# A change to a kernel

A Trainium2 kernel in raw Bass. Each change is traced through the code before it is run; then its result is given, and at the end why.

## The inputs

The reference program's inputs, by name, type and shape:

~~~text
x: float32 [32, 32, 256]
cond_2048: float32 [32, 256]
L0_cond_coupling: float32 [256, 256]
L0_cond_bias: float32 [256]
L0_ffn_router_w: float32 [256, 32]
L0_ffn_w_gate: float32 [32, 256, 96]
L0_ffn_w_up: float32 [32, 256, 96]
L0_ffn_w_down: float32 [32, 96, 256]
L0_ffn_ws_gate: float32 [256, 512]
L0_ffn_ws_up: float32 [256, 512]
L0_ffn_ws_down: float32 [512, 256]
~~~

## The kernel

This version passes the check below. Parts that the changes do not touch are left out, as marked.

~~~python
import concourse.bass as bass
from concourse import mybir
from contextlib import ExitStack
F32 = mybir.dt.float32
F16 = mybir.dt.float16
ALU = mybir.AluOpType
ACT = mybir.ActivationFunctionType
P = 128
B, T, H = 32, 32, 256
E, I, SI, TOPK = 32, 96, 512, 4
NH = H // P
SPC = P // B
NC = T // SPC
SW = NH * B
GT = 4
GC = GT * P
NG = (E * I + SI) // GC
NGR = E * I // GC
UW = 8 * I
NU = E // 8 + 1
NCONV = 3 * NH * NU
HID = NG * GC
STG = 4 * SPC
DT, EPS, ALPHA, BETA, CLAMP = 0.01, 0.08, 0.7, 0.8, 20.0
CQ = [DT / 2, DT / 2, DT, DT / 6]
CP = [v * EPS for v in CQ]
CPSUM = [DT / 6 * EPS * w for w in (1, 2, 2, 1)]
PSHIFT = ALPHA / BETA
WSCALE = 16.0
CSCALE = 1.0 / WSCALE / 16.0
LOW = -1.0e30
HIGH = 1.0e30
def build(nc, x, cond, coupling, bias, router_w, w_gate, w_up, w_down, ws_gate, ws_up, ws_down, out):
    ctx = ExitStack()
    with ctx:
        def sb(name, shape, dt=F32):
            return ctx.enter_context(nc.sbuf_tensor(name, shape, dt))
        def pb(name, shape, dt=F32):
            return ctx.enter_context(nc.psum_tensor(name, shape, dt))
        def sem(name):
            return ctx.enter_context(nc.semaphore(name))
# ... lines 42 to 44 left out
        bias_row = sb("bias_row", [NH, P])
        bias_dt = sb("bias_dt", [P, NH])
# ... lines 47 to 50 left out
        router = sb("router", [P, NH, E])
        identf = sb("identf", [P, P])
        ident16 = sb("ident16", [P, P], F16)
        q_new = sb("q_new", [P, NH, SPC, B])
        q_raw = sb("q_raw", [P, NH, B])
# ... lines 56 to 63 left out
        sq = sb("sq", [P, NH, B])
        cubic = sb("cubic", [P, NH, B])
        base = sb("base", [P, NH, B])
        base3 = sb("base3", [P, NH, B])
        qdp = sb("qdp", [P, 4, NH, B])
        qd_half = sb("qd_half", [P, NH, B])
        qd_full = sb("qd_full", [P, NH, B])
        dq = sb("dq", [P, 3, NH, B])
        dsum = sb("dsum", [P, 4, NH, B])
        slope = sb("slope", [P, NH, B])
        pk = sb("pk", [P, 4, NH, B])
        pacc = sb("pacc", [P, 4, NH, B])
        stage_g = sb("stage_g", [P, 2, NH, UW])
        stage_u = sb("stage_u", [P, 2, NH, UW])
        stage_d = sb("stage_d", [P, 2, UW // P, H])
        wg_hi = sb("wg_hi", [P, NH, HID], F16)
        wg_lo = sb("wg_lo", [P, NH, HID], F16)
        wu_hi = sb("wu_hi", [P, NH, HID], F16)
        wu_lo = sb("wu_lo", [P, NH, HID], F16)
        wd = sb("wd", [P, HID // P, 2, H], F16)
        silu = sb("silu", [P, 2, GC])
        hid = sb("hid", [P, NG, GC])
        hid_hi = sb("hid_hi", [P, NG, GC], F16)
        hid_lo = sb("hid_lo", [P, NG, GC], F16)
# ... lines 88 to 99 left out
        comb = sb("comb", [P, E])
        part = sb("part", [P, H])
        ps_gate = [pb(f"ps_gate{i}", [P, GC]) for i in range(2)]
        ps_up = [pb(f"ps_up{i}", [P, GC]) for i in range(2)]
        ps_hidT = pb("ps_hidT", [P, 2 * GT, P], F16)
        ps_out = pb("ps_out", [P, 2 * H])
        ps_scan = pb("ps_scan", [P, GC])
        ps_misc = pb("ps_misc", [P, GC])
        ps_logit = ps_misc[:, 0:E]
        ps_coupled = ps_scan[:, 0:SW].rearrange("p (n b) -> p n b", n=NH)
        cond_in, bias_in, coup_in, router_in = sem("cond_in"), sem("bias_in"), sem("coup_in"), sem("router_in")
        x0_in, x_in = sem("x0_in"), sem("x_in")
        w_in = [[sem(f"w{kind}_in{u}") for kind in "gud"] for u in range(NU)]
        zeroed, ident_ok, consts_ok = sem("zeroed"), sem("ident_ok"), sem("consts_ok")
        coup_mm, coup_hi_ok, coup_lo_ok, cond_mm, bias_mm = (
            sem("coup_mm"), sem("coup_hi_ok"), sem("coup_lo_ok"), sem("cond_mm"), sem("bias_mm"))
        bias_ok, xT_mm, drive_ok = sem("bias_ok"), sem("xT_mm"), sem("drive_ok")
        drive_now_ok = sem("drive_now_ok")
        w_hi_ok, w_lo_ok = sem("w_hi_ok"), sem("w_lo_ok")
        y_ok, p_ok, coupled = sem("y_ok"), sem("p_ok"), sem("coupled")
        th_hi_ok, th_ok, th_lo_ok = sem("th_hi_ok"), sem("th_ok"), sem("th_lo_ok")
        sq_ok, qd_ok, dq_ok, dsum_ok = sem("sq_ok"), sem("qd_ok"), sem("dq_ok"), sem("dsum_ok")
        qdp_pool, qdp_ok = sem("qdp_pool"), sem("qdp_ok")
        slope_ok, cubic_ok, base_ok, base3_ok, pacc_ok, raw_ok = (
            sem("slope_ok"), sem("cubic_ok"), sem("base_ok"), sem("base3_ok"), sem("pacc_ok"),
            sem("raw_ok"))
        qhi_ok, qlo_ok, tok_ok = sem("qhi_ok"), sem("qlo_ok"), sem("tok_ok")
        gate_mm, up_mm, hidT_mm, down_mm = sem("gate_mm"), sem("up_mm"), sem("hidT_mm"), sem("down_mm")
        silu_ok, hid_ok, hhi_ok, hlo_ok, hidT_ok = (
            sem("silu_ok"), sem("hid_ok"), sem("hhi_ok"), sem("hlo_ok"), sem("hidT_ok"))
        logit_mm, logit_ok, half_ok, tz_ok = sem("logit_mm"), sem("logit_ok"), sem("half_ok"), sem("tz_ok")
        route_step = sem("route_step")
        part_ok, res_ok, out_sent = sem("part_ok"), sem("res_ok"), sem("out_sent")
        def first(c):
            return isinstance(c, int) and c == 0
        def arg(s, k):
            return q_new[:, :, (s - 1) % SPC, :] if k == 0 else y[:, k - 1, :, :]
        def pieces_for(g):
            return 3 * NH * min(NU, ((g + 1) * GC - 1) // UW + 1)
# ... lines 139 to 147 left out
        PIECES_0 = [[i] for i in range(STG)]
        PIECES_1 = [[STG + i] if STG + i < NCONV else [] for i in range(STG)]
        NO_PIECES = [[]] * STG
        def ps_xT(c, n):
            bank = (ps_gate[1], ps_up[0], ps_up[1], ps_out)[c % 4]
            return bank[:, n * P:(n + 1) * P]
        TURN_LAG, DOWN_LAG = 3, 5
        BLOCK = 3 * H * GT + 2 * 3 * NH * GC + 2 * GT * P
        def slot_at(b, columns):
            return (b * BLOCK + columns) * STG // (NG * BLOCK)
        MATRIX = [[] for _ in range(2 * STG)]
# ... lines 159 to 175 left out
        def after(kind, g):
            return max(i for i, units in enumerate(MATRIX) if any(u[:2] == (kind, g) for u in units)) + 1
        def segments(g):
            out, unit, end = [], g * GC, (g + 1) * GC
            while unit < end:
                e = unit // I
                stop = min(end, (e + 1) * I if e < E else unit + GC // 4)
                out.append((e if e < E else None, unit - g * GC, stop - g * GC))
                unit = stop
            return out
        VECTOR, SCALAR = ([[] for _ in range(2 * STG)] for _ in range(2))
        vector_load, scalar_load = [0] * STG, [0] * STG
        vector_load[1] = vector_load[2] = 400
        VECTOR_ROOM, SCALAR_ROOM = 1180, 1060
        def place(table, load, room, item, columns, slot):
            while load[slot % STG] + columns > room:
                slot += 1
            load[slot % STG] += columns
            table[slot].append(item)
            return slot
        at = after("down", NG - 1)
        for j in range(2):
            at = place(VECTOR, vector_load, VECTOR_ROOM, ("finish", 0, j), H + 60, at)
        for g in range(NG):
            at = place(SCALAR, scalar_load, SCALAR_ROOM, ("silu", g, 0), GC, after("gate", g))
            at = max(at, after("up", g))
            for j, (_, a, b) in enumerate(segments(g)):
                at = place(VECTOR, vector_load, VECTOR_ROOM, ("product", g, j), b - a + 100, at)
            at = place(SCALAR, scalar_load, SCALAR_ROOM, ("high", g, 0), GC, at + 1)
            for j in range(2):
                at = place(VECTOR, vector_load, VECTOR_ROOM, ("low", g, j), GC // 2 + 60, at + 1 - j)
            assert at < min(i for i, u in enumerate(MATRIX) if ("turn", g, 0) in u) + 1, (g, at)
            at = after("turn", g)
            for j in range(2):
                at = place(SCALAR, scalar_load, SCALAR_ROOM, ("turned", g, j), GC, at)
# ... lines 211 to 247 left out
        def _(pool):
# ... lines 249 to 254 left out
            def sums(c, s, k):
# ... lines 256 to 259 left out
                def tanh_low():
                    pool.wait_ge(th_ok, n + 1)
                    tt(th_lo[:, :, :], th[:, :, :], th_hi[:, :, :], sub).then_inc(th_lo_ok, 1)
                pool.wait_ge(y_ok, n + 1)
                if k == 0:
                    if s == 0:
                        pool.wait_ge(drive_now_ok, c + 1)
                    tt(qd_half[:, :, :], q, d, add).then_inc(qd_ok, 1)
                    tanh_low()
                    pool.wait_ge(qd_ok, 2 * done + 1)
                    pool.wait_ge(p_ok, n + 1)
                    tt(qdp[:, 0, :, :], qd_half[:, :, :], pk[:, 0, :, :], sub).then_inc(qdp_pool, 1)
                    tt(qd_full[:, :, :], qd_half[:, :, :], d, add).then_inc(qd_ok, 1)
                    return
                if k == 1:
                    pool.wait_ge(p_ok, n + 1)
                    tt(qdp[:, 1, :, :], qd_half[:, :, :], pk[:, 1, :, :], sub).then_inc(qdp_pool, 1)
                    tanh_low()
                    tt(dq[:, 0, :, :], arg(s, k), q, sub).then_inc(dq_ok, 1)
                    pool.wait_ge(dq_ok, 3 * done + 1)
                    tt(dsum[:, 0, :, :], dq[:, 0, :, :], d, add).then_inc(dsum_ok, 1)
                    return
                tt(dq[:, k - 1, :, :], arg(s, k), q, sub).then_inc(dq_ok, 1)
                tanh_low()
                pool.wait_ge(dq_ok, 3 * done + k)
                for i in (1, 2) if k == 2 else (3,):
                    pool.wait_ge(dsum_ok, 4 * done + i)
                    tt(dsum[:, i, :, :], dsum[:, i - 1, :, :], dq[:, k - 1, :, :], add).then_inc(dsum_ok, 1)
            def q_low(c, s):
                n = c * SPC + s + 1
                pool.wait_ge(y_ok, 4 * n + 1)
                pool.wait_ge(qhi_ok, n)
                if s == 0 and not first(c):
                    pool.wait_ge(tok_ok, 2 * c)
                nc.gpsimd.tensor_tensor(q_lo[:, :, s, :], q_new[:, :, s, :], q_hi[:, :, s, :], ALU.subtract)\
                    .then_inc(qlo_ok, 1)
            def chunk(c):
                for s in range(SPC):
                    for k in range(4):
                        sums(c, s, k)
                        if k == 0 and s > 0:
                            q_low(c, s - 1)
                q_low(c, SPC - 1)
# ... lines 303 to 307 left out
        def _(act):
            act.wait_ge(coup_mm, 1)
            nc.scalar.activation(coup_hi[:, :, :], ps_gate[0][:, :].rearrange("p (n m) -> p n m", n=NH), ACT.Copy,
                                 scale=WSCALE).then_inc(coup_hi_ok, 1)
            act.wait_ge(bias_mm, 1)
            nc.scalar.activation(bias_dt[:, :], ps_misc[:, 0:NH], ACT.Copy, scale=DT / 2, bias=-PSHIFT * DT / 2)\
                .then_inc(bias_ok, 1)
            act.wait_ge(bias_ok, 1)
            def drive_of(c):
                act.wait_ge(xT_mm, c + 1)
                for n in range(NH):
                    nc.scalar.activation(drive[:, c, n, :, :], ps_xT(c, n).rearrange("p (s b) -> p s b", b=B),
                                         ACT.Identity, scale=DT / 2, bias=bias_dt[:, n:n + 1]).then_inc(drive_ok, 1)
            def tanh(c, s, k):
                act.wait_ge(y_ok, c * STG + 4 * s + k + 1)
                nc.scalar.activation(th_hi[:, :, :], arg(s, k), ACT.Tanh).then_inc(th_hi_ok, 1)
                nc.scalar.activation(th[:, :, :], arg(s, k), ACT.Tanh).then_inc(th_ok, 1)
                nc.scalar.activation(sq[:, :, :], arg(s, k), ACT.Square).then_inc(sq_ok, 1)
            def q_high(c, s):
                act.wait_ge(y_ok, 4 * (c * SPC + s + 1) + 1)
                if s == 0 and not first(c):
                    act.wait_ge(tok_ok, 2 * c)
                nc.scalar.activation(q_hi[:, :, s, :], q_new[:, :, s, :], ACT.Copy).then_inc(qhi_ok, 1)
            def split_high(piece):
                u, kind, n = piece // (3 * NH), piece // NH % 3, piece % NH
                if n == 0:
                    act.wait_ge(w_in[u][kind], 16 if kind == 2 else 16 * NH)
                src, hi, _ = weight_piece(u, kind, n)
                nc.scalar.activation(hi, src, ACT.Copy, scale=WSCALE).then_inc(w_hi_ok, 1)
            def silu_of(f, g):
                act.wait_ge(gate_mm, NG * f + g + 1)
                if g >= 2:
                    act.wait_ge(hid_ok, NG * f + g - 1)
                elif not first(f):
                    act.wait_ge(hid_ok, NG * f)
                nc.scalar.activation(silu[:, g % 2, :], ps_gate[g % 2][:, :], ACT.Silu, scale=1 / WSCALE)\
                    .then_inc(silu_ok, 1)
            def hidden_high(f, g):
                act.wait_ge(hid_ok, NG * f + g + 1)
                nc.scalar.activation(hid_hi[:, g, :], hid[:, g, :], ACT.Copy).then_inc(hhi_ok, 1)
            def hidden_turned(f, g, j):
                act.wait_ge(hidT_mm, NG * f + g + 1)
                half = slice(j * GT, (j + 1) * GT)
                nc.scalar.activation(hidT[:, g, half, :], ps_hidT[:, half, :], ACT.Copy).then_inc(hidT_ok, 1)
            def route_tanh(f):
                act.wait_ge(half_ok, f + 1)
                nc.scalar.activation(tz[:, :], logit[:, 0:E], ACT.Tanh, scale=0.5, bias=half_max[:, 0:1])\
                    .then_inc(tz_ok, 1)
            def ffn_work(f, items):
                for kind, g, j in items:
                    if kind == "silu":
                        silu_of(f, g)
                    elif kind == "high":
                        hidden_high(f, g)
                    else:
                        hidden_turned(f, g, j)
            def chunk(c, scan, ffn, pieces, before=True):
                for i in range(STG):
                    s, k = i // 4, i % 4
                    if scan:
                        tanh(c, s, k)
                        if k == 0 and s > 0:
                            q_high(c, s - 1)
                    if ffn and i == 2:
                        route_tanh(c - 1)
                    for piece in pieces[i]:
                        split_high(piece)
                    if scan and not ffn and i > STG - NC:
                        drive_of(i - (STG - NC))
                    if ffn and before:
                        ffn_work(c - 2, SCALAR[i + STG])
                    if ffn:
                        ffn_work(c - 1, SCALAR[i])
                if scan:
                    q_high(c, SPC - 1)
# ... lines 383 to 391 left out
        def _(dve):
            stt, tt, ts = nc.vector.scalar_tensor_tensor, nc.vector.tensor_tensor, nc.vector.tensor_scalar
            dve.wait_ge(coup_hi_ok, 1)
            stt(out=coup_lo[:, :, :], in0=ps_gate[0][:, :].rearrange("p (n m) -> p n m", n=NH), scalar=WSCALE,
                in1=coup_hi[:, :, :], op0=ALU.mult, op1=ALU.subtract).then_inc(coup_lo_ok, 1)
            dve.wait_ge(cond_mm, 1)
            c0 = ps_coupled
            nc.vector.tensor_copy(q_new[:, :, SPC - 1, :], c0).then_inc(y_ok, 1)
            ts(pk[:, 0, :, :], c0, -PSHIFT, DT / 2, ALU.add, ALU.mult).then_inc(p_ok, 1)
            def before_coupling(c, s, k):
                n, done = c * STG + 4 * s + k, c * SPC + s
                yk, q = arg(s, k), arg(s, 0)
                dve.wait_ge(y_ok, n + 1)
                dve.wait_ge(p_ok, n + 1)
                stt(out=slope[:, :, :], in0=pk[:, k, :, :], scalar=-BETA * 2 / DT, in1=yk, op0=ALU.mult, op1=ALU.add)\
                    .then_inc(slope_ok, 1)
                if k >= 2:
                    if k == 2:
                        dve.wait_ge(qd_ok, 2 * done + 2)
                    stt(out=qdp[:, k, :, :], in0=pk[:, k, :, :], scalar=-CQ[k] * 2 / DT,
                        in1=qd_full[:, :, :] if k == 2 else q, op0=ALU.mult, op1=ALU.add).then_inc(qdp_ok, 1)
                dve.wait_ge(sq_ok, n + 1)
                stt(out=cubic[:, :, :], in0=sq[:, :, :], scalar=-3.0, in1=yk, op0=ALU.add, op1=ALU.mult)\
                    .then_inc(cubic_ok, 1)
                dve.wait_ge(slope_ok, n + 1)
                if k < 3:
                    stt(out=pk[:, k + 1, :, :], in0=slope[:, :, :], scalar=CP[k] * DT / 2, in1=pk[:, 0, :, :],
                        op0=ALU.mult, op1=ALU.add).then_inc(p_ok, 1)
                if k > 0:
                    dve.wait_ge(pacc_ok, 4 * done + k)
                stt(out=pacc[:, k, :, :], in0=slope[:, :, :], scalar=CPSUM[k] * DT / 2,
                    in1=pacc[:, k - 1, :, :] if k > 0 else pk[:, 0, :, :],
                    op0=ALU.mult, op1=ALU.add).then_inc(pacc_ok, 1)
                dve.wait_ge(cubic_ok, n + 1)
                if k < 2:
                    dve.wait_ge(qdp_pool, 2 * done + k + 1)
                else:
                    dve.wait_ge(qdp_ok, 2 * done + k - 1)
                stt(out=base[:, :, :], in0=cubic[:, :, :], scalar=-CQ[k] / 3, in1=qdp[:, k, :, :],
                    op0=ALU.mult, op1=ALU.add).then_inc(base_ok, 1)
                dve.wait_ge(base_ok, n + 1)
                if k == 3:
                    dve.wait_ge(dsum_ok, 4 * (done + 1))
                    stt(out=base3[:, :, :], in0=dsum[:, 3, :, :], scalar=1 / 3, in1=base[:, :, :],
                        op0=ALU.mult, op1=ALU.add).then_inc(base3_ok, 1)
                    dve.wait_ge(pacc_ok, 4 * (done + 1))
                    ts(pk[:, 0, :, :], pacc[:, 3, :, :], (CLAMP - PSHIFT) * DT / 2, (-CLAMP - PSHIFT) * DT / 2, ALU.min, ALU.max)\
                        .then_inc(p_ok, 1)
                    dve.wait_ge(base3_ok, done + 1)
            def after_coupling(c, s, k):
                n, done = c * STG + 4 * s + k, c * SPC + s
                dve.wait_ge(coupled, n + 1)
                if k < 3:
                    stt(out=y[:, k, :, :], in0=ps_coupled, scalar=CQ[k] / WSCALE, in1=base[:, :, :],
                        op0=ALU.mult, op1=ALU.add).then_inc(y_ok, 1)
                    return
                stt(out=q_raw[:, :, :], in0=ps_coupled, scalar=CQ[3] / WSCALE, in1=base3[:, :, :],
                    op0=ALU.mult, op1=ALU.add).then_inc(raw_ok, 1)
                dve.wait_ge(raw_ok, done + 1)
                if s == 0 and not first(c):
                    dve.wait_ge(logit_mm, c)
                ts(q_new[:, :, s, :], q_raw[:, :, :], CLAMP, -CLAMP, ALU.min, ALU.max).then_inc(y_ok, 1)
            def copy_chunk(c):
                if not first(c):
                    dve.wait_ge(up_mm, NG * c)
                dve.wait_ge(qhi_ok, SPC * (c + 1))
                nc.vector.tensor_copy(tok_hi[:, :, :], q_hi[:, :, :, :].rearrange("p n s b -> p n (s b)"))\
                    .then_inc(tok_ok, 1)
                dve.wait_ge(qlo_ok, SPC * (c + 1))
                nc.vector.tensor_copy(tok_lo[:, :, :], q_lo[:, :, :, :].rearrange("p n s b -> p n (s b)"))\
                    .then_inc(tok_ok, 1)
            def split_low(piece):
                u, kind, n = piece // (3 * NH), piece // NH % 3, piece % NH
                dve.wait_ge(w_hi_ok, piece + 1)
                src, hi, lo = weight_piece(u, kind, n)
                stt(out=lo, in0=src, scalar=WSCALE, in1=hi, op0=ALU.mult, op1=ALU.subtract).then_inc(w_lo_ok, 1)
            LINKS = 10
            def route_pick(f):
                r = LINKS * f
                dve.wait_ge(logit_mm, f + 1)
                if first(f):
                    dve.wait_ge(consts_ok, 1)
                nc.vector.tensor_copy(logit[:, 0:E], ps_logit).then_inc(route_step, 1)
                nc.vector.max(out=top8[:, :], in_=ps_logit).then_inc(route_step, 1)
                dve.wait_ge(route_step, r + 2)
                nc.vector.memset(top8[:, TOPK:8], LOW).then_inc(route_step, 1)
                dve.wait_ge(route_step, r + 3)
                ts(half_max[:, :], top8[:, 0:1], -0.5, None, ALU.mult).then_inc(half_ok, 1)
                nc.vector.match_replace(out=marked[:, :], in_to_replace=top8[:, :], in_values=logit[:, :],
                                        imm_value=HIGH).then_inc(route_step, 1)
            def route_weights(f):
                r = LINKS * f
                if not first(f):
                    dve.wait_ge(hid_ok, NG * f)
                dve.wait_ge(tz_ok, f + 1)
                ts(ez_den[:, :], tz[:, :], -1.0, 1.0, ALU.mult, ALU.add).then_inc(route_step, 1)
                dve.wait_ge(route_step, r + 5)
                nc.vector.reciprocal(ez_rec[:, :], ez_den[:, :]).then_inc(route_step, 1)
                dve.wait_ge(route_step, r + 6)
                stt(out=ez[:, :], in0=tz[:, :], scalar=1.0, in1=ez_rec[:, :], op0=ALU.add, op1=ALU.mult)\
                    .then_inc(route_step, 1)
                dve.wait_ge(route_step, r + 7)
                stt(out=ez_top[:, :], in0=marked[:, 0:E], scalar=HIGH, in1=ez[:, :], op0=ALU.is_ge, op1=ALU.mult,
                    accum_out=ez_sum[:, :]).then_inc(route_step, 1)
                dve.wait_ge(route_step, r + 8)
                nc.vector.reciprocal(ez_inv[:, :], ez_sum[:, :]).then_inc(route_step, 1)
                dve.wait_ge(route_step, r + 9)
                ts(comb[:, :], ez_top[:, :], ez_inv[:, 0:1], CSCALE, ALU.mult, ALU.mult).then_inc(route_step, 1)
            def hidden(f, g, j):
                if j == 0:
                    dve.wait_ge(silu_ok, NG * f + g + 1)
                    dve.wait_ge(up_mm, NG * f + g + 1)
                    if g == 0:
                        dve.wait_ge(route_step, LINKS * (f + 1))
                e, a, b = segments(g)[j]
                last = stt(out=hid[:, g, a:b], in0=ps_up[g % 2][:, a:b],
                           scalar=CSCALE if e is None else comb[:, e:e + 1], in1=silu[:, g % 2, a:b],
                           op0=ALU.mult, op1=ALU.mult)
                if j == len(segments(g)) - 1:
                    last.then_inc(hid_ok, 1)
            def hidden_low(f, g, j):
                if j == 0:
                    dve.wait_ge(hhi_ok, NG * f + g + 1)
                half = slice(j * GC // 2, (j + 1) * GC // 2)
                tt(hid_lo[:, g, half], hid[:, g, half], hid_hi[:, g, half], ALU.subtract).then_inc(hlo_ok, 1)
# ... lines 517 to 523 left out
            def ffn_work(f, items):
                for kind, g, j in items:
                    if kind == "product":
                        hidden(f, g, j)
                    elif kind == "low":
                        hidden_low(f, g, j)
                    else:
                        finish(f, j)
            def chunk(c, scan, ffn, pieces, before=True):
                if scan:
                    if isinstance(c, int):
                        dve.wait_ge(drive_ok, NH * (1 if c == 0 else NC))
                    if not first(c):
                        dve.wait_ge(dsum_ok, 4 * SPC * c)
                    nc.vector.tensor_copy(drive_now[:, :, :, :], drive[:, c, :, :, :]).then_inc(drive_now_ok, 1)
                for i in range(STG):
                    s, k = i // 4, i % 4
                    if scan:
                        before_coupling(c, s, k)
                    for piece in pieces[i]:
                        split_low(piece)
                    if ffn and before:
                        ffn_work(c - 2, VECTOR[i + STG])
                    if ffn:
                        ffn_work(c - 1, VECTOR[i])
                    if scan:
                        after_coupling(c, s, k)
                    if ffn and i == 1:
                        route_pick(c - 1)
                    if ffn and i == 2:
                        route_weights(c - 1)
                if scan:
                    copy_chunk(c)
            chunk(0, True, False, PIECES_0)
            chunk(1, True, True, PIECES_1, before=False)
            with dve.Fori(2, NC) as c:
                chunk(c, True, True, NO_PIECES)
            chunk(NC, False, True, NO_PIECES)
# ... lines 562 to 564 left out
        def _(pe):
            mm = nc.tensor.matmul
            def x_transposed(c):
                if c == 0:
                    pe.wait_ge(x0_in, 16 * SPC)
                elif c == 1:
                    pe.wait_ge(x_in, 16 * SPC)
                if c >= 4:
                    pe.wait_ge(drive_ok, NH * (c - 3))
                for n in range(NH):
                    last = nc.tensor.transpose(ps_xT(c, n), x_tok[:, c, n * P:(n + 1) * P], identf[:, :])
                last.then_inc(xT_mm, 1)
            def couple(c, s, k):
                n = c * STG + 4 * s + k
                pe.wait_ge(th_hi_ok, n + 1)
                for m in range(NH):
                    to = slice(m * P, (m + 1) * P)
                    acc = ps_scan[:, m * B:(m + 1) * B]
                    mm(acc, coup_hi[:, 0, to], th_hi[:, 0, :], start=True, stop=False)
                    mm(acc, coup_hi[:, 1, to], th_hi[:, 1, :], start=False, stop=False)
                    mm(acc, coup_lo[:, 0, to], th_hi[:, 0, :], start=False, stop=False)
                    mm(acc, coup_lo[:, 1, to], th_hi[:, 1, :], start=False, stop=False)
                    pe.wait_ge(th_lo_ok, n + 1)
                    mm(acc, coup_hi[:, 0, to], th_lo[:, 0, :], start=False, stop=False)
                    last = mm(acc, coup_hi[:, 1, to], th_lo[:, 1, :], start=False, stop=True)
                last.then_inc(coupled, 1)
            def project(ps, hi, lo, g, i):
                n, term = i // 3, i % 3
                tok, w = ((tok_hi, hi), (tok_hi, lo), (tok_lo, hi))[term]
                return mm(ps[:, :], tok[:, n, :], w[:, n, g * GC:(g + 1) * GC], start=(i == 0), stop=(i == 3 * NH - 1))
            def unit(f, kind, g, i, weights_new):
                n = NG * f + g
                if kind == "gate":
# ... lines 598 to 607 left out
                    if i == 3 * NH - 1:
                        last.then_inc(gate_mm, 1)
                elif kind == "up":
                    if i == 0:
                        if g >= 2:
                            pe.wait_ge(hid_ok, n - 1)
                        elif g == 0 and not first(f):
                            pe.wait_ge(hid_ok, n)
                    last = project(ps_up[g % 2], wu_hi, wu_lo, g, i)
                    if i == 3 * NH - 1:
                        last.then_inc(up_mm, 1)
                elif kind == "turn":
                    pe.wait_ge(hlo_ok, 2 * (n + 1))
                    if g > 0 or not first(f):
                        pe.wait_ge(hidT_ok, 2 * n)
# ... lines 623 to 626 left out
                else:
# ... lines 628 to 635 left out
                              start=False, stop=final, skip_group_check=True)
                    if i == GT - 1:
                        last.then_inc(down_mm, 1)
            def logits(f):
                for n in range(NH):
                    last = mm(ps_logit, q_new[:, n, :, :].rearrange("p s b -> p (s b)"), router[:, n, :],
                              start=(n == 0), stop=(n == NH - 1))
                last.then_inc(logit_mm, 1)
            def chunk(c, scan, ffn, weights_new=False, before=True):
                if ffn:
                    if weights_new:
                        pe.wait_ge(router_in, 16)
                        pe.wait_ge(drive_ok, NH * NC)
                    pe.wait_ge(y_ok, c * STG + 1)
                    logits(c - 1)
                for i in range(STG):
                    s, k = i // 4, i % 4
                    if scan:
                        couple(c, s, k)
                    if scan and not ffn and i > STG - NC:
                        x_transposed(i - (STG - NC))
                    if ffn and before:
                        for kind, g, j in MATRIX[i + STG]:
                            unit(c - 2, kind, g, j, False)
                    if ffn:
                        for kind, g, j in MATRIX[i]:
                            unit(c - 1, kind, g, j, weights_new)
# ... lines 663 to 670 left out
            for n in range(NH):
                last = nc.tensor.transpose(ps_scan[:, n * B:(n + 1) * B], cond_row[:, n * P:(n + 1) * P],
                                           identf[0:B, 0:B])
            last.then_inc(cond_mm, 1)
            pe.wait_ge(bias_in, 16)
            nc.tensor.transpose(ps_misc[:, 0:NH], bias_row[:, :], identf[0:NH, 0:NH]).then_inc(bias_mm, 1)
            x_transposed(0)
            pe.wait_ge(coup_lo_ok, 1)
            pe.wait_ge(p_ok, 1)
            chunk(0, True, False)
            chunk(1, True, True, weights_new=True, before=False)
            with pe.Fori(2, NC) as c:
# ... lines 683 to 687 left out
_INS = ["x", "cond_2048", "L0_cond_coupling", "L0_cond_bias", "L0_ffn_router_w", "L0_ffn_w_gate", "L0_ffn_w_up",
        "L0_ffn_w_down", "L0_ffn_ws_gate", "L0_ffn_ws_up", "L0_ffn_ws_down"]
_OUTS = [((B, T, H), "float32")]
def kernel(**inputs):
# ... lines 692 to 697 left out
    for name in _INS:
        a = _np.ascontiguousarray(inputs[name])
        arrays[f"in_{name}_dram"] = a
        args.append(nc.dram_tensor(f"in_{name}_dram", a.shape, _mybir.dt.from_np(a.dtype), kind="ExternalInput").ap())
    for i, (shape, dtype) in enumerate(_OUTS):
        dt = _mybir.dt.from_np(_np.dtype(dtype))
        args.append(nc.dram_tensor(f"out_{i}_dram", shape, dt, kind="ExternalOutput").ap())
# ... lines 705 to 708 left out
~~~

## The check

Each version is built for the chip and then run in the instruction-level simulator with its race detector on. The run must end, and the outputs must be finite and agree with the reference within bounds. A version can fail by a data race, a semaphore race, a deadlock, NaN or inf, wrong values, a read of memory that it has not written, or a refusal by the build. The simulator fills memory that was never written with NaN and refuses most reads of bytes that still belong to an earlier tile.

## Change 1, to the kernel above

~~~diff
--- before.py
+++ after.py
@@ -24,7 +24,6 @@
 DT, EPS, ALPHA, BETA, CLAMP = 0.01, 0.08, 0.7, 0.8, 20.0
 CQ = [DT / 2, DT / 2, DT, DT / 6]
 CP = [v * EPS for v in CQ]
-CPSUM = [DT / 6 * EPS * w for w in (1, 2, 2, 1)]
 PSHIFT = ALPHA / BETA
 WSCALE = 16.0
 CSCALE = 1.0 / WSCALE / 16.0
@@ -64,15 +63,16 @@
         sq = sb("sq", [P, NH, B])
         cubic = sb("cubic", [P, NH, B])
         base = sb("base", [P, NH, B])
-        base3 = sb("base3", [P, NH, B])
         qdp = sb("qdp", [P, 4, NH, B])
         qd_half = sb("qd_half", [P, NH, B])
         qd_full = sb("qd_full", [P, NH, B])
         dq = sb("dq", [P, 3, NH, B])
-        dsum = sb("dsum", [P, 4, NH, B])
+        dsum = sb("dsum", [P, 5, NH, B])
         slope = sb("slope", [P, NH, B])
         pk = sb("pk", [P, 4, NH, B])
-        pacc = sb("pacc", [P, 4, NH, B])
+        psum = sb("psum", [P, 4, NH, B])
+        p_three = sb("p_three", [P, NH, B])
+        p_clip = sb("p_clip", [P, NH, B])
         stage_g = sb("stage_g", [P, 2, NH, UW])
         stage_u = sb("stage_u", [P, 2, NH, UW])
         stage_d = sb("stage_d", [P, 2, UW // P, H])
@@ -81,7 +81,7 @@
         wu_hi = sb("wu_hi", [P, NH, HID], F16)
         wu_lo = sb("wu_lo", [P, NH, HID], F16)
         wd = sb("wd", [P, HID // P, 2, H], F16)
-        silu = sb("silu", [P, 2, GC])
+        silu = sb("silu", [P, 4, GC])
         hid = sb("hid", [P, NG, GC])
         hid_hi = sb("hid_hi", [P, NG, GC], F16)
         hid_lo = sb("hid_lo", [P, NG, GC], F16)
@@ -100,12 +100,11 @@
         comb = sb("comb", [P, E])
         part = sb("part", [P, H])
         ps_gate = [pb(f"ps_gate{i}", [P, GC]) for i in range(2)]
-        ps_up = [pb(f"ps_up{i}", [P, GC]) for i in range(2)]
+        ps_up = [pb(f"ps_up{i}", [P, GC]) for i in range(3)]
         ps_hidT = pb("ps_hidT", [P, 2 * GT, P], F16)
         ps_out = pb("ps_out", [P, 2 * H])
         ps_scan = pb("ps_scan", [P, GC])
-        ps_misc = pb("ps_misc", [P, GC])
-        ps_logit = ps_misc[:, 0:E]
+        ps_logit = ps_scan[:, SW:SW + E]
         ps_coupled = ps_scan[:, 0:SW].rearrange("p (n b) -> p n b", n=NH)
         cond_in, bias_in, coup_in, router_in = sem("cond_in"), sem("bias_in"), sem("coup_in"), sem("router_in")
         x0_in, x_in = sem("x0_in"), sem("x_in")
@@ -116,13 +115,13 @@
         bias_ok, xT_mm, drive_ok = sem("bias_ok"), sem("xT_mm"), sem("drive_ok")
         drive_now_ok = sem("drive_now_ok")
         w_hi_ok, w_lo_ok = sem("w_hi_ok"), sem("w_lo_ok")
-        y_ok, p_ok, coupled = sem("y_ok"), sem("p_ok"), sem("coupled")
+        y_ok, pk_ok, coupled = sem("y_ok"), sem("pk_ok"), sem("coupled")
         th_hi_ok, th_ok, th_lo_ok = sem("th_hi_ok"), sem("th_ok"), sem("th_lo_ok")
         sq_ok, qd_ok, dq_ok, dsum_ok = sem("sq_ok"), sem("qd_ok"), sem("dq_ok"), sem("dsum_ok")
         qdp_pool, qdp_ok = sem("qdp_pool"), sem("qdp_ok")
-        slope_ok, cubic_ok, base_ok, base3_ok, pacc_ok, raw_ok = (
-            sem("slope_ok"), sem("cubic_ok"), sem("base_ok"), sem("base3_ok"), sem("pacc_ok"),
-            sem("raw_ok"))
+        psum_ok, p_three_ok, p_clip_ok, p0_ok = sem("psum_ok"), sem("p_three_ok"), sem("p_clip_ok"), sem("p0_ok")
+        slope_ok, cubic_ok, base_ok, raw_ok = (
+            sem("slope_ok"), sem("cubic_ok"), sem("base_ok"), sem("raw_ok"))
         qhi_ok, qlo_ok, tok_ok = sem("qhi_ok"), sem("qlo_ok"), sem("tok_ok")
         gate_mm, up_mm, hidT_mm, down_mm = sem("gate_mm"), sem("up_mm"), sem("hidT_mm"), sem("down_mm")
         silu_ok, hid_ok, hhi_ok, hlo_ok, hidT_ok = (
@@ -130,6 +129,10 @@
         logit_mm, logit_ok, half_ok, tz_ok = sem("logit_mm"), sem("logit_ok"), sem("half_ok"), sem("tz_ok")
         route_step = sem("route_step")
         part_ok, res_ok, out_sent = sem("part_ok"), sem("res_ok"), sem("out_sent")
+        def up_bank(g):
+            return ps_up[g % 2 if g < NG - 1 else 2]
+        def silu_slot(g):
+            return silu[:, g % 3 if g < NG - 1 else 3, :]
         def first(c):
             return isinstance(c, int) and c == 0
         def arg(s, k):
@@ -148,10 +151,12 @@
         PIECES_0 = [[i] for i in range(STG)]
         PIECES_1 = [[STG + i] if STG + i < NCONV else [] for i in range(STG)]
         NO_PIECES = [[]] * STG
+        LOW_0 = [[]] + PIECES_0[:-1]
+        LOW_1 = PIECES_0[-1:] + PIECES_1[:-1]
         def ps_xT(c, n):
             bank = (ps_gate[1], ps_up[0], ps_up[1], ps_out)[c % 4]
             return bank[:, n * P:(n + 1) * P]
-        TURN_LAG, DOWN_LAG = 3, 5
+        TURN_LAG, DOWN_LAG = 4, 6
         BLOCK = 3 * H * GT + 2 * 3 * NH * GC + 2 * GT * P
         def slot_at(b, columns):
             return (b * BLOCK + columns) * STG // (NG * BLOCK)
@@ -183,9 +188,10 @@
                 out.append((e if e < E else None, unit - g * GC, stop - g * GC))
                 unit = stop
             return out
+        ROUTE_PICK, ROUTE_WEIGHTS = 2, 3
         VECTOR, SCALAR = ([[] for _ in range(2 * STG)] for _ in range(2))
         vector_load, scalar_load = [0] * STG, [0] * STG
-        vector_load[1] = vector_load[2] = 400
+        vector_load[ROUTE_PICK] = vector_load[ROUTE_WEIGHTS] = 400
         VECTOR_ROOM, SCALAR_ROOM = 1180, 1060
         def place(table, load, room, item, columns, slot):
             while load[slot % STG] + columns > room:
@@ -198,13 +204,13 @@
             at = place(VECTOR, vector_load, VECTOR_ROOM, ("finish", 0, j), H + 60, at)
         for g in range(NG):
             at = place(SCALAR, scalar_load, SCALAR_ROOM, ("silu", g, 0), GC, after("gate", g))
-            at = max(at, after("up", g))
+            at = max(at, after("up", g) + 1)
             for j, (_, a, b) in enumerate(segments(g)):
                 at = place(VECTOR, vector_load, VECTOR_ROOM, ("product", g, j), b - a + 100, at)
             at = place(SCALAR, scalar_load, SCALAR_ROOM, ("high", g, 0), GC, at + 1)
             for j in range(2):
                 at = place(VECTOR, vector_load, VECTOR_ROOM, ("low", g, j), GC // 2 + 60, at + 1 - j)
-            assert at < min(i for i, u in enumerate(MATRIX) if ("turn", g, 0) in u) + 1, (g, at)
+            assert at <= after("turn", g) - 1
             at = after("turn", g)
             for j in range(2):
                 at = place(SCALAR, scalar_load, SCALAR_ROOM, ("turned", g, j), GC, at)
@@ -267,12 +273,12 @@
                     tt(qd_half[:, :, :], q, d, add).then_inc(qd_ok, 1)
                     tanh_low()
                     pool.wait_ge(qd_ok, 2 * done + 1)
-                    pool.wait_ge(p_ok, n + 1)
+                    tt(qd_full[:, :, :], qd_half[:, :, :], d, add).then_inc(qd_ok, 1)
+                    pool.wait_ge(p0_ok, done + 1)
                     tt(qdp[:, 0, :, :], qd_half[:, :, :], pk[:, 0, :, :], sub).then_inc(qdp_pool, 1)
-                    tt(qd_full[:, :, :], qd_half[:, :, :], d, add).then_inc(qd_ok, 1)
                     return
                 if k == 1:
-                    pool.wait_ge(p_ok, n + 1)
+                    pool.wait_ge(pk_ok, 3 * done + 1)
                     tt(qdp[:, 1, :, :], qd_half[:, :, :], pk[:, 1, :, :], sub).then_inc(qdp_pool, 1)
                     tanh_low()
                     tt(dq[:, 0, :, :], arg(s, k), q, sub).then_inc(dq_ok, 1)
@@ -283,8 +289,20 @@
                 tanh_low()
                 pool.wait_ge(dq_ok, 3 * done + k)
                 for i in (1, 2) if k == 2 else (3,):
-                    pool.wait_ge(dsum_ok, 4 * done + i)
+                    pool.wait_ge(dsum_ok, 5 * done + i)
                     tt(dsum[:, i, :, :], dsum[:, i - 1, :, :], dq[:, k - 1, :, :], add).then_inc(dsum_ok, 1)
+                pool.wait_ge(pk_ok, 3 * done + k)
+                if k == 2:
+                    tt(psum[:, 0, :, :], pk[:, 1, :, :], pk[:, 2, :, :], add).then_inc(psum_ok, 1)
+                    pool.wait_ge(psum_ok, 4 * done + 1)
+                    tt(psum[:, 1, :, :], psum[:, 0, :, :], pk[:, 2, :, :], add).then_inc(psum_ok, 1)
+                else:
+                    pool.wait_ge(dsum_ok, 5 * done + 4)
+                    tt(dsum[:, 4, :, :], dsum[:, 3, :, :], pk[:, 3, :, :], sub).then_inc(dsum_ok, 1)
+                    pool.wait_ge(psum_ok, 4 * done + 2)
+                    tt(psum[:, 2, :, :], psum[:, 1, :, :], pk[:, 3, :, :], add).then_inc(psum_ok, 1)
+                    pool.wait_ge(psum_ok, 4 * done + 3)
+                    tt(psum[:, 3, :, :], psum[:, 2, :, :], pk[:, 0, :, :], sub).then_inc(psum_ok, 1)
             def q_low(c, s):
                 n = c * SPC + s + 1
                 pool.wait_ge(y_ok, 4 * n + 1)
@@ -310,7 +328,7 @@
             nc.scalar.activation(coup_hi[:, :, :], ps_gate[0][:, :].rearrange("p (n m) -> p n m", n=NH), ACT.Copy,
                                  scale=WSCALE).then_inc(coup_hi_ok, 1)
             act.wait_ge(bias_mm, 1)
-            nc.scalar.activation(bias_dt[:, :], ps_misc[:, 0:NH], ACT.Copy, scale=DT / 2, bias=-PSHIFT * DT / 2)\
+            nc.scalar.activation(bias_dt[:, :], ps_up[2][:, 0:NH], ACT.Copy, scale=DT / 2, bias=-PSHIFT * DT / 2)\
                 .then_inc(bias_ok, 1)
             act.wait_ge(bias_ok, 1)
             def drive_of(c):
@@ -323,6 +341,9 @@
                 nc.scalar.activation(th_hi[:, :, :], arg(s, k), ACT.Tanh).then_inc(th_hi_ok, 1)
                 nc.scalar.activation(th[:, :, :], arg(s, k), ACT.Tanh).then_inc(th_ok, 1)
                 nc.scalar.activation(sq[:, :, :], arg(s, k), ACT.Square).then_inc(sq_ok, 1)
+            def new_p(c, s):
+                act.wait_ge(p_clip_ok, c * SPC + s)
+                nc.scalar.activation(pk[:, 0, :, :], p_clip[:, :, :], ACT.Copy, scale=1 / 3).then_inc(p0_ok, 1)
             def q_high(c, s):
                 act.wait_ge(y_ok, 4 * (c * SPC + s + 1) + 1)
                 if s == 0 and not first(c):
@@ -336,11 +357,11 @@
                 nc.scalar.activation(hi, src, ACT.Copy, scale=WSCALE).then_inc(w_hi_ok, 1)
             def silu_of(f, g):
                 act.wait_ge(gate_mm, NG * f + g + 1)
-                if g >= 2:
-                    act.wait_ge(hid_ok, NG * f + g - 1)
-                elif not first(f):
-                    act.wait_ge(hid_ok, NG * f)
-                nc.scalar.activation(silu[:, g % 2, :], ps_gate[g % 2][:, :], ACT.Silu, scale=1 / WSCALE)\
+                if 3 <= g < NG - 1:
+                    act.wait_ge(hid_ok, NG * f + g - 2)
+                elif g < 3 and not first(f):
+                    act.wait_ge(hid_ok, NG * f + g - 3)
+                nc.scalar.activation(silu_slot(g), ps_gate[g % 2][:, :], ACT.Silu, scale=1 / WSCALE)\
                     .then_inc(silu_ok, 1)
             def hidden_high(f, g):
                 act.wait_ge(hid_ok, NG * f + g + 1)
@@ -366,9 +387,11 @@
                     s, k = i // 4, i % 4
                     if scan:
                         tanh(c, s, k)
+                        if k == 0 and not (first(c) and s == 0):
+                            new_p(c, s)
                         if k == 0 and s > 0:
                             q_high(c, s - 1)
-                    if ffn and i == 2:
+                    if ffn and i == ROUTE_PICK:
                         route_tanh(c - 1)
                     for piece in pieces[i]:
                         split_high(piece)
@@ -397,60 +420,61 @@
             dve.wait_ge(cond_mm, 1)
             c0 = ps_coupled
             nc.vector.tensor_copy(q_new[:, :, SPC - 1, :], c0).then_inc(y_ok, 1)
-            ts(pk[:, 0, :, :], c0, -PSHIFT, DT / 2, ALU.add, ALU.mult).then_inc(p_ok, 1)
+            ts(pk[:, 0, :, :], c0, -PSHIFT, DT / 2, ALU.add, ALU.mult).then_inc(p0_ok, 1)
             def before_coupling(c, s, k):
                 n, done = c * STG + 4 * s + k, c * SPC + s
                 yk, q = arg(s, k), arg(s, 0)
                 dve.wait_ge(y_ok, n + 1)
-                dve.wait_ge(p_ok, n + 1)
-                stt(out=slope[:, :, :], in0=pk[:, k, :, :], scalar=-BETA * 2 / DT, in1=yk, op0=ALU.mult, op1=ALU.add)\
-                    .then_inc(slope_ok, 1)
-                if k >= 2:
-                    if k == 2:
-                        dve.wait_ge(qd_ok, 2 * done + 2)
-                    stt(out=qdp[:, k, :, :], in0=pk[:, k, :, :], scalar=-CQ[k] * 2 / DT,
-                        in1=qd_full[:, :, :] if k == 2 else q, op0=ALU.mult, op1=ALU.add).then_inc(qdp_ok, 1)
+                if k > 0:
+                    dve.wait_ge(pk_ok, 3 * done + k)
+                    stt(out=slope[:, :, :], in0=pk[:, k, :, :], scalar=-BETA * 2 / DT, in1=yk,
+                        op0=ALU.mult, op1=ALU.add).then_inc(slope_ok, 1)
+                if k == 2:
+                    dve.wait_ge(qd_ok, 2 * done + 2)
+                    stt(out=qdp[:, 2, :, :], in0=pk[:, 2, :, :], scalar=-2.0, in1=qd_full[:, :, :],
+                        op0=ALU.mult, op1=ALU.add).then_inc(qdp_ok, 1)
                 dve.wait_ge(sq_ok, n + 1)
                 stt(out=cubic[:, :, :], in0=sq[:, :, :], scalar=-3.0, in1=yk, op0=ALU.add, op1=ALU.mult)\
                     .then_inc(cubic_ok, 1)
-                dve.wait_ge(slope_ok, n + 1)
+                if k == 0:
+                    dve.wait_ge(p0_ok, done + 1)
+                    stt(out=slope[:, :, :], in0=pk[:, 0, :, :], scalar=-BETA * 2 / DT, in1=yk,
+                        op0=ALU.mult, op1=ALU.add).then_inc(slope_ok, 1)
                 if k < 3:
+                    dve.wait_ge(slope_ok, n + 1)
                     stt(out=pk[:, k + 1, :, :], in0=slope[:, :, :], scalar=CP[k] * DT / 2, in1=pk[:, 0, :, :],
-                        op0=ALU.mult, op1=ALU.add).then_inc(p_ok, 1)
-                if k > 0:
-                    dve.wait_ge(pacc_ok, 4 * done + k)
-                stt(out=pacc[:, k, :, :], in0=slope[:, :, :], scalar=CPSUM[k] * DT / 2,
-                    in1=pacc[:, k - 1, :, :] if k > 0 else pk[:, 0, :, :],
-                    op0=ALU.mult, op1=ALU.add).then_inc(pacc_ok, 1)
-                dve.wait_ge(cubic_ok, n + 1)
+                        op0=ALU.mult, op1=ALU.add).then_inc(pk_ok, 1)
+                    dve.wait_ge(cubic_ok, n + 1)
+                else:
+                    dve.wait_ge(dsum_ok, 5 * (done + 1))
+                    stt(out=qdp[:, 3, :, :], in0=dsum[:, 4, :, :], scalar=1 / 3, in1=q,
+                        op0=ALU.mult, op1=ALU.add).then_inc(qdp_ok, 1)
                 if k < 2:
                     dve.wait_ge(qdp_pool, 2 * done + k + 1)
                 else:
                     dve.wait_ge(qdp_ok, 2 * done + k - 1)
                 stt(out=base[:, :, :], in0=cubic[:, :, :], scalar=-CQ[k] / 3, in1=qdp[:, k, :, :],
                     op0=ALU.mult, op1=ALU.add).then_inc(base_ok, 1)
-                dve.wait_ge(base_ok, n + 1)
-                if k == 3:
-                    dve.wait_ge(dsum_ok, 4 * (done + 1))
-                    stt(out=base3[:, :, :], in0=dsum[:, 3, :, :], scalar=1 / 3, in1=base[:, :, :],
-                        op0=ALU.mult, op1=ALU.add).then_inc(base3_ok, 1)
-                    dve.wait_ge(pacc_ok, 4 * (done + 1))
-                    ts(pk[:, 0, :, :], pacc[:, 3, :, :], (CLAMP - PSHIFT) * DT / 2, (-CLAMP - PSHIFT) * DT / 2, ALU.min, ALU.max)\
-                        .then_inc(p_ok, 1)
-                    dve.wait_ge(base3_ok, done + 1)
             def after_coupling(c, s, k):
                 n, done = c * STG + 4 * s + k, c * SPC + s
+                dve.wait_ge(base_ok, n + 1)
                 dve.wait_ge(coupled, n + 1)
                 if k < 3:
                     stt(out=y[:, k, :, :], in0=ps_coupled, scalar=CQ[k] / WSCALE, in1=base[:, :, :],
                         op0=ALU.mult, op1=ALU.add).then_inc(y_ok, 1)
                     return
-                stt(out=q_raw[:, :, :], in0=ps_coupled, scalar=CQ[3] / WSCALE, in1=base3[:, :, :],
+                stt(out=q_raw[:, :, :], in0=ps_coupled, scalar=CQ[3] / WSCALE, in1=base[:, :, :],
                     op0=ALU.mult, op1=ALU.add).then_inc(raw_ok, 1)
                 dve.wait_ge(raw_ok, done + 1)
                 if s == 0 and not first(c):
                     dve.wait_ge(logit_mm, c)
                 ts(q_new[:, :, s, :], q_raw[:, :, :], CLAMP, -CLAMP, ALU.min, ALU.max).then_inc(y_ok, 1)
+                dve.wait_ge(psum_ok, 4 * (done + 1))
+                stt(out=p_three[:, :, :], in0=slope[:, :, :], scalar=3 * CP[3] * DT / 2, in1=psum[:, 3, :, :],
+                    op0=ALU.mult, op1=ALU.add).then_inc(p_three_ok, 1)
+                dve.wait_ge(p_three_ok, done + 1)
+                ts(p_clip[:, :, :], p_three[:, :, :], 3 * (CLAMP - PSHIFT) * DT / 2, 3 * (-CLAMP - PSHIFT) * DT / 2,
+                   ALU.min, ALU.max).then_inc(p_clip_ok, 1)
             def copy_chunk(c):
                 if not first(c):
                     dve.wait_ge(up_mm, NG * c)
@@ -504,8 +528,8 @@
                     if g == 0:
                         dve.wait_ge(route_step, LINKS * (f + 1))
                 e, a, b = segments(g)[j]
-                last = stt(out=hid[:, g, a:b], in0=ps_up[g % 2][:, a:b],
-                           scalar=CSCALE if e is None else comb[:, e:e + 1], in1=silu[:, g % 2, a:b],
+                last = stt(out=hid[:, g, a:b], in0=up_bank(g)[:, a:b],
+                           scalar=CSCALE if e is None else comb[:, e:e + 1], in1=silu_slot(g)[:, a:b],
                            op0=ALU.mult, op1=ALU.mult)
                 if j == len(segments(g)) - 1:
                     last.then_inc(hid_ok, 1)
@@ -534,28 +558,27 @@
                     if isinstance(c, int):
                         dve.wait_ge(drive_ok, NH * (1 if c == 0 else NC))
                     if not first(c):
-                        dve.wait_ge(dsum_ok, 4 * SPC * c)
+                        dve.wait_ge(dsum_ok, 5 * SPC * c)
                     nc.vector.tensor_copy(drive_now[:, :, :, :], drive[:, c, :, :, :]).then_inc(drive_now_ok, 1)
                 for i in range(STG):
                     s, k = i // 4, i % 4
-                    if scan:
-                        before_coupling(c, s, k)
                     for piece in pieces[i]:
                         split_low(piece)
                     if ffn and before:
                         ffn_work(c - 2, VECTOR[i + STG])
                     if ffn:
                         ffn_work(c - 1, VECTOR[i])
+                    if ffn and i == ROUTE_PICK:
+                        route_pick(c - 1)
+                    if ffn and i == ROUTE_WEIGHTS:
+                        route_weights(c - 1)
                     if scan:
+                        before_coupling(c, s, k)
                         after_coupling(c, s, k)
-                    if ffn and i == 1:
-                        route_pick(c - 1)
-                    if ffn and i == 2:
-                        route_weights(c - 1)
                 if scan:
                     copy_chunk(c)
-            chunk(0, True, False, PIECES_0)
-            chunk(1, True, True, PIECES_1, before=False)
+            chunk(0, True, False, LOW_0)
+            chunk(1, True, True, LOW_1, before=False)
             with dve.Fori(2, NC) as c:
                 chunk(c, True, True, NO_PIECES)
             chunk(NC, False, True, NO_PIECES)
@@ -574,9 +597,16 @@
                 for n in range(NH):
                     last = nc.tensor.transpose(ps_xT(c, n), x_tok[:, c, n * P:(n + 1) * P], identf[:, :])
                 last.then_inc(xT_mm, 1)
-            def couple(c, s, k):
+            def logits(f):
+                for n in range(NH):
+                    last = mm(ps_logit, q_new[:, n, :, :].rearrange("p s b -> p (s b)"), router[:, n, :],
+                              start=(n == 0), stop=(n == NH - 1))
+                last.then_inc(logit_mm, 1)
+            def couple(c, s, k, route):
                 n = c * STG + 4 * s + k
                 pe.wait_ge(th_hi_ok, n + 1)
+                if route:
+                    logits(c - 1)
                 for m in range(NH):
                     to = slice(m * P, (m + 1) * P)
                     acc = ps_scan[:, m * B:(m + 1) * B]
@@ -609,11 +639,11 @@
                         last.then_inc(gate_mm, 1)
                 elif kind == "up":
                     if i == 0:
-                        if g >= 2:
+                        if 2 <= g < NG - 1:
                             pe.wait_ge(hid_ok, n - 1)
-                        elif g == 0 and not first(f):
-                            pe.wait_ge(hid_ok, n)
-                    last = project(ps_up[g % 2], wu_hi, wu_lo, g, i)
+                        elif g < 2 and not first(f):
+                            pe.wait_ge(hid_ok, n - 2)
+                    last = project(up_bank(g), wu_hi, wu_lo, g, i)
                     if i == 3 * NH - 1:
                         last.then_inc(up_mm, 1)
                 elif kind == "turn":
@@ -636,22 +666,17 @@
                               start=False, stop=final, skip_group_check=True)
                     if i == GT - 1:
                         last.then_inc(down_mm, 1)
-            def logits(f):
-                for n in range(NH):
-                    last = mm(ps_logit, q_new[:, n, :, :].rearrange("p s b -> p (s b)"), router[:, n, :],
-                              start=(n == 0), stop=(n == NH - 1))
-                last.then_inc(logit_mm, 1)
             def chunk(c, scan, ffn, weights_new=False, before=True):
                 if ffn:
                     if weights_new:
                         pe.wait_ge(router_in, 16)
                         pe.wait_ge(drive_ok, NH * NC)
-                    pe.wait_ge(y_ok, c * STG + 1)
-                    logits(c - 1)
                 for i in range(STG):
                     s, k = i // 4, i % 4
                     if scan:
-                        couple(c, s, k)
+                        couple(c, s, k, ffn and i == ROUTE_PICK - 1)
+                    elif ffn and i == ROUTE_PICK - 1:
+                        logits(c - 1)
                     if scan and not ffn and i > STG - NC:
                         x_transposed(i - (STG - NC))
                     if ffn and before:
@@ -673,10 +698,10 @@
                                            identf[0:B, 0:B])
             last.then_inc(cond_mm, 1)
             pe.wait_ge(bias_in, 16)
-            nc.tensor.transpose(ps_misc[:, 0:NH], bias_row[:, :], identf[0:NH, 0:NH]).then_inc(bias_mm, 1)
+            nc.tensor.transpose(ps_up[2][:, 0:NH], bias_row[:, :], identf[0:NH, 0:NH]).then_inc(bias_mm, 1)
             x_transposed(0)
             pe.wait_ge(coup_lo_ok, 1)
-            pe.wait_ge(p_ok, 1)
+            pe.wait_ge(p0_ok, 1)
             chunk(0, True, False)
             chunk(1, True, True, weights_new=True, before=False)
             with pe.Fori(2, NC) as c:
~~~

### Trace

1. Hunks in order.
- `CPSUM`, `base3`, `pacc` go; `dsum` gets 5 slots; `psum`, `p_three`, `p_clip` are new; `silu` gets 4 slots.
- `ps_misc` goes, `ps_up` gets a third bank, `ps_logit` moves to `ps_scan[:, 64:96]`.
- Semaphores: `p_ok` splits into `pk_ok`, `p0_ok`; new `psum_ok`, `p_three_ok`, `p_clip_ok`.
- `up_bank`, `silu_slot`, `LOW_0`, `LOW_1`, lags 4/6, route slots 2/3, placement shifts.
- Pool: `pk` waits, `dsum` counts of 5, `psum` chain.
- Act: bias from `ps_up[2]`, `new_p`, `silu_of` waits, `route_tanh` at i = 2.
- DVE: `before_coupling` and `after_coupling` rewritten, slot order changed.
- PE: `logits` inside `couple` at i = 1, `up` waits, `pe.wait_ge(y_ok, c * STG + 1)` removed, bias transpose to `ps_up[2]`.

2. Numbers. NH = 2, SPC = 4, NC = 8, SW = 64, NG = 7, STG = 16, NCONV = 30. PSUM: 2 + 3 + 1 + 1 + 1 = 8 banks, as before. SBUF per partition, one [NH, B] slot = 256 B: -256 + 256 + 512 + 4096 (`silu`) = +4608 B. The total cannot be formed, as allocations are left out.

3. Algebra. With a = slope·EPS·DT·DT/2: pk1 = p0 + a0/2, pk2 = p0 + a1/2, pk3 = p0 + a2. `psum[3]` = pk1 + 2·pk2 + pk3 − p0 = 3p0 + a0/2 + a1 + a2. `p_three` adds 3·CP[3]·DT/2·slope3 = a3/2. A third is p0 + a0/6 + a1/3 + a2/3 + a3/6, the old `pacc[3]`. `qdp[3]` = q + (dsum3 − pk3)/3; the old scalar −CQ[3]·2/DT = −1/3 agrees, and −CQ[2]·2/DT = −2.0. Values match.

4. Counts. `pk_ok` rises 3 per step, `psum_ok` 4, `dsum_ok` 1 + 2 + 2 = 5, `p0_ok` once at start plus once per `new_p`. Step done = 1: `new_p` waits `p_clip_ok >= 1` and raises `p0_ok` to 2 = done + 1. At done = 31 the waits are `pk_ok` 93 + k, `psum_ok` 128, `dsum_ok` 160, all reached. `new_p` overwrites `pk[0]` after `p_clip_ok`, which follows `psum_ok >= 4(done+1)`, so Pool's last read is complete; DVE's reads precede `pk_ok`, which Pool waited on.

5. Removed waits in `before_coupling`: `p_ok`, `pacc_ok`, `base3_ok`, `base_ok` (moved to `after_coupling`), `slope_ok` and `cubic_ok`. The old code waited on the last two at every k. In the new code `dve.wait_ge(slope_ok, n + 1)` and `dve.wait_ge(cubic_ok, n + 1)` are both indented under `if k < 3:`. Does anything order the k = 3 reads?

6. DVE at c = 0, s = 0, k = 3 (n = 3, done = 0):
- waits `y_ok >= 4`, `pk_ok >= 3`; writes `slope` (`slope_ok` to 4);
- waits `sq_ok >= 4`; writes `cubic` (`cubic_ok` to 4);
- waits `dsum_ok >= 5`; writes `qdp[3]` (`qdp_ok` to 2);
- waits `qdp_ok >= 2`; `stt(out=base, in0=cubic, ...)` reads `cubic`.
No wait on `cubic_ok >= 4` stands between the write and the read. `dsum_ok >= 5` comes from Pool, whose chain waits on `y_ok`, `th_ok`, `dq_ok` and `pk_ok >= 3`; none of these follows the k = 3 `cubic` write. The only other link is `qdp_ok >= 2`, the completion of a later DVE instruction.

7. Does that link count? The Trainium skill, "PSUM — Partial Sum Buffer", states that the VectorE queue is strict FIFO and that an engine-attached increment fires on completion of its instruction. The Trainium skill, "VectorE: DVE Perf Modes", warns that a same-engine read-after-write is unsafe between consecutive ops, and states that a semaphore or one intervening DVE op removes the stale read. Here the `qdp[3]` op intervenes and its completion is waited for, so it started after the `cubic` write on an in-order pipe and finished before `base` issues. The read is covered by `dve.wait_ge(qdp_ok, 2 * done + k - 1)`, though only indirectly. `slope` at k = 3 is read by `p_three` after waits on `base_ok`, `raw_ok` and `psum_ok`, the first two from later DVE ops.

8. PSUM bank of `ps_scan`, now holding logits and the coupled sums. Scan chunk, i = 1: `logits` follows `th_hi_ok >= n + 1`, which follows `y_ok` from DVE's read of `ps_coupled` at i = 0. Its group ends before the couple groups start. DVE reads `ps_logit` in `route_pick` at i = 2, with `pe.wait_ge(th_hi_ok, n + 1)` guarding couple(2). Act's tanh at i = 2 waits `y_ok >= 16c + 3`, raised by `after_coupling` at i = 1. `route_pick` comes after that on DVE, at the head of slot 2, waiting only `logit_mm >= f + 1`.

9. Follow c = 1, i = 2 (n = 18). DVE raises `y_ok` to 19 at the end of slot 1. Act then runs tanh and raises `th_hi_ok` to 19. PE passes its wait and writes `ps_scan[:, 0:32]` and `[:, 32:64]` with `start=True`, all 128 partitions. DVE meanwhile runs `split_low` for piece 17, the `VECTOR[2]` items, then `tensor_copy(logit, ps_logit)` and `nc.vector.max(..., in_=ps_logit)`, reading columns 64:96 of the same bank. `route_step` is waited on only by DVE. PE's printed waits in `couple` are `th_hi_ok` and `th_lo_ok`; `th_lo_ok` comes from Pool after `th_ok`, not from DVE's reads, and the first four matmuls precede it anyway. The printed waits in `unit` are on `hid_ok`, `hlo_ok` and `hidT_ok`; part of `unit` is left out, but a slot-1 wait on slot-2 routing is not among the printed lines. The Trainium skill, "PSUM — Partial Sum Buffer", states that a TensorE write and a VectorE read on one bank × quadrant collide even at disjoint columns. The pair is unordered: a bank conflict. It recurs for c = 2..7.

10. Cycle check at routing. Act i = 2: tanh, then `route_tanh` waits `half_ok`, raised in `route_pick` before `before_coupling(2)` waits on `sq_ok`, which tanh already raised. `route_weights` at i = 3 waits `tz_ok` from slot 2. DVE's `logit_mm >= c` wait at i = 3 is met at i = 1. These waits all point backward. `VECTOR` placement depends on `MATRIX`, which is left out, so the new assert and product g = 0 falling after slot 3 cannot be run by hand.

11. Last chunk: `logits(7)` lost its `y_ok >= 129` wait and reads `q_new[3]`, written by DVE at the end of chunk 7, and writes the bank DVE read for `q_raw`. Ordering would rest on the left-out gate waits in slot 0. It is a possible second race, met much later.

12. Slot reuse. `silu` slot 0 serves g = 0, 3; next-round g = 0 waits 7f − 3, product g = 3 of f − 1. g = 1 waits 7f − 2 (g = 4), g = 2 waits 7f − 1 (g = 5). Up bank 0 last served g = 4: count 7f − 2 = n − 2; bank 1, g = 5: 7f − 1 = n − 2. g = 6 is covered by g = 5's wait 7f + 4 on PE and 7f + 3 on Act. `LOW_0` and `LOW_1` still cover pieces 0..29. The bias read of `ps_up[2]` precedes `drive_ok`, which PE waits on in chunk 1.

13. Weighing. The k = 3 `cubic` read is ordered only indirectly; if counted against the change, it is also a data race. The unordered PE write and DVE read of the `ps_scan` bank at c = 1, i = 2 exists on every schedule and comes before the last-chunk question. The build assert and SBUF space stay unverified. The forecast is a data race on the `ps_scan` bank.

Verdict before the run: it fails with a data race (chance of passing: 13 in 100).

### Result

The version failed with a data race.

~~~text
PsumBankConflict: PSUM bank conflict (core 0): PE WRITE(ps_scan) and the earlier DVE READ(ps_scan) both use PSUM bank 7, partitions 0-31, and nothing orders them: the earlier instruction is DVE instruction #133 and engine PE is only synchronized with DVE instructions through #130.
Prior Instruction I-1627 : DVE Max out=[dt.float32@top8_set:[[8, 128], [1, 8]]] in=[dt.float32@ps_scan_set+64:[[512, 128], [1, 32]]]  update:S[route_step]++1
Current Instruction I-2922 :  PE Matmult wait:S[th_hi_ok]>=19 out=[dt.float32@ps_scan_set:[[512, 128], [1, 32]]] in=[dt.float16@th_hi_set:[[64, 128], [1, 32]], dt.float16@coup_hi_set:[[512, 128], [1, 128]]] start_tensor_calc=True stop_tensor_calc=False tile_size=(128, 128) tile_position=(0, 0) 
~~~

## Trying a fix

Step 9 found it: DVE #133 is the `Max` on `ps_logit`; PE, ordered only through #130, passes `th_hi_ok` >= 19. `half_ok` follows both logit reads, so PE must wait for it. Step 11's last-chunk path also lacks its printed `y_ok` guard.

~~~diff
--- before.py
+++ after.py
@@ -675,6 +675,9 @@
                     s, k = i // 4, i % 4
                     if scan:
+                        if ffn and i == ROUTE_PICK:
+                            pe.wait_ge(half_ok, c)
                         couple(c, s, k, ffn and i == ROUTE_PICK - 1)
                     elif ffn and i == ROUTE_PICK - 1:
+                        pe.wait_ge(y_ok, c * STG + 1)
                         logits(c - 1)
                     if scan and not ffn and i > STG - NC:
~~~

`half_ok` reaches `c` only after DVE waited for `route_step` r + 2, so the copy and `Max` are complete before couple at i = 2 writes the bank. DVE needs PE units of slot 1 or earlier there, likely no deadlock. `y_ok` ends at 129, which the last chunk needs. The remaining risk is a fault in later chunks, in slot placement or in the left-out waits, which the first stop hid. Chance of passing: 84 in 100.

The patched version passed the check.

The run confirms that PE's wait on `half_ok` removes the conflict; it was not made on a chip. That PE must wait on `half_ok` is too strict: any count that is reached only after both logit reads would order the pair, such as `route_step` at `LINKS * (c - 1) + 2`, which was not run. The patch cures the fault and keeps the shared bank. It gives up an overlap: the slot 2 coupling matmuls, and PE work behind them, now start after DVE's `VECTOR` items, both logit reads and `half_max`. The restored `y_ok` wait was not tested alone, so its need is not proven; whether `unit` already orders that path rests on left-out lines.

## Why change 1 failed

The message reports a breach of the rule that step 9 names: a TensorE write and a VectorE read of one bank × quadrant collide even at disjoint columns, so on a chip an overlap of the two ends the run with status 1004 and can return wrong data to the read. Before the change the separate bank `ps_misc` protected the logit reads from the coupling matmuls.

The trace in hindsight. The forecast was right, and step 9 decided it. Its piece 17 is right, since `LOW_1[2]` is [17]. Step 8 is wrong in two details: `route_pick` is not at the head of slot 2, because `split_low` and the `ffn_work` items come before it (as step 9 says), and at f = 0 it waits on `consts_ok` as well as on `logit_mm`. Neither detail orders PE behind the reads, so the verdict stands. Steps 2, 9, 10 and 11 rested partly on left-out lines (allocations, `unit`, `MATRIX`). The runs settle the space and assert doubts: the build passed. The patched version keeps the k = 3 `cubic` read without a `cubic_ok` wait (steps 6, 7), and the detector accepts it, which settles nothing for the chip. The runs shown do not settle step 11's doubt, since the patched version waits on `y_ok` there and the first run stopped before the last chunk.

To carry over. When a PSUM result is moved into spare columns of a bank that matmuls keep writing, check for each VectorE or ScalarE read of it that the next matmul into the same bank and quadrant is ordered after the read completes, by its own wait or through a chain of waits; disjoint columns do not protect it.
